# A change to a kernel

A Trainium2 kernel in Tile. Each change is traced through the code before it is run; then its result is given, and at the end why.

## The inputs

The reference program's inputs, by name, type and shape:

~~~text
L0_attn_x: float32 [2, 2048, 256]
L0_attn_means: float32 [8, 256]
L0_attn_prompt_weight: float32 [16, 256]
L0_attn_x_proj_weight: float32 [64, 256]
L0_attn_dt_projs_weight: float32 [256, 32]
L0_attn_dt_projs_bias: float32 [256]
L0_attn_A_logs: float32 [256, 16]
L0_attn_Ds: float32 [256]
L0_ffn_w_gate: float32 [256, 8]
L0_ffn_w1: float32 [8, 256, 512]
L0_ffn_w3: float32 [8, 256, 512]
L0_ffn_w2: float32 [8, 512, 256]
~~~

## The kernel

This version passes the check below. Parts that the changes do not touch are left out, as marked.

~~~python
from contextlib import ExitStack
import concourse.bass as bass
import concourse.tile as tile
from concourse import mybir
from concourse._compat import with_exitstack
from concourse.ap import dram_disjoint_views
from concourse.masks import make_identity, make_upper_triangular
F32 = mybir.dt.float32
BF16 = mybir.dt.bfloat16
I32 = mybir.dt.int32
AF = mybir.ActivationFunctionType
ALU = mybir.AluOpType
AX = mybir.AxisListType
PSUM = bass.MemoryType.PSUM
DRAM = bass.MemoryType.DRAM
P = 128
CH = 512
LN_EPS = 1e-5
NORM_EPS_SQ = 1e-24
LOWEST = -3.0e38
@with_exitstack
def scan_moe_kernel(
    ctx: ExitStack,
    tc: tile.TileContext,
    x: bass.AP,
    choosers: bass.AP,
    prompt_wT: bass.AP,
    x_proj_wT: bass.AP,
    dt_wT: bass.AP,
    dt_bias: bass.AP,
    a_logs: bass.AP,
    ds_: bass.AP,
    w_up: bass.AP,
    w_down: bass.AP,
    out: bass.AP,
):
    nc = tc.nc
    B, L, D = x.shape
    E = w_up.shape[0]
    K = choosers.shape[2] - E
    NS = prompt_wT.shape[1]
    R = dt_wT.shape[0]
    H = w_down.shape[2] * P // D
    J = L // P
    ND = D // P
    NH = H // P
    NCH = L // CH
    JC = CH // P
    XP = R + 2 * NS
    TS = P
    NT = (2 * B * L - E) // TS + E
    SH = 4
    MID = (E + 1) / 2
    HC = CH // 2
    BJ = B * J
    assert K == E == 8 and R == 32 and L % CH == 0 and H == CH
    NQ = 4
    Q = NS // NQ
    G = P // Q
    assert Q * G == P and G == 32
    cst = ctx.enter_context(tc.tile_pool(name="cst", bufs=1))
    lst = ctx.enter_context(tc.tile_pool(name="lst", bufs=4))
    pre = ctx.enter_context(tc.tile_pool(name="pre", bufs=4))
    prep = ctx.enter_context(tc.tile_pool(name="prep", bufs=2))
    scn = ctx.enter_context(tc.tile_pool(name="scn", bufs=2))
    ffn = ctx.enter_context(tc.tile_pool(name="ffn", bufs=2))
    ps_s = ctx.enter_context(tc.tile_pool(name="ps_s", bufs=1, space=PSUM))
    ps_t = ctx.enter_context(tc.tile_pool(name="ps_t", bufs=2, space=PSUM))
    ps_h = ctx.enter_context(tc.tile_pool(name="ps_h", bufs=1, space=PSUM))
    ps_m = ctx.enter_context(tc.tile_pool(name="ps_m", bufs=2, space=PSUM))
    front = ctx.enter_context(ExitStack())
    tok = front.enter_context(tc.tile_pool(name="tok", bufs=8))
    sml = front.enter_context(tc.tile_pool(name="sml", bufs=1))
    dram = ctx.enter_context(tc.tile_pool(name="dram", bufs=1, space=DRAM))
    w_row = cst.tile([P, NT], I32, name="w_row")
    line_of = [cst.tile([P, J], I32, name=f"line_of{b}") for b in range(B)]
    token_of = cst.tile([P, NT], I32, name="token_of")
    first = [cst.tile([K, NCH], F32, name=f"first{b}") for b in range(B)]
    ROWS = B * L + TS
    xn_d = dram.tile([ROWS, D + SH], F32, name="xn")
    out_rows = out.rearrange("b l d -> (b l) d")
    bc_d = [
        [dram.tile([2 * NS, CH], F32, name=f"bc{b}_{c}") for c in range(NCH)] for b in range(B)
    ]
    traced = nc.cur_bb.bb.instructions
    start_of_order = len(traced)
    def keep_order(instructions):
        order = {}
        for ins in instructions:
            if ins.engine in order:
                tc.add_manual_dep(ins, order[ins.engine].name, behind, reason="in the order of the text")
            order[ins.engine] = ins
    KE = K + E
    chosen_by = cst.tile([P, ND, KE], F32, name="chosen_by")
# ... lines 95 to 97 left out
    def load_x(b: int, j0: int, pool=tok):
        xt = pool.tile([P, JC, D + SH], F32, tag="tok", name="xt")
        nc.sync.dma_start(xt[:, :, 0:D], x_rows[b][:, j0 : j0 + JC, :])
        return xt
    xts = [load_x(b, j0) for b in range(B) for j0 in range(0, J, JC)]
    ident = cst.tile([P, P], F32, name="ident")
    make_identity(nc, ident)
    for xt in xts:
        nc.gpsimd.memset(xt[:, :, D:], 0.0)
    before = cst.tile([P, P], F32, name="before")
    make_upper_triangular(nc, before, val=1.0, diag=False)
    ones = cst.tile([P, P], F32, name="ones")
    nc.vector.memset(ones, 1.0)
    mask = cst.tile([P, G], F32, name="mask")
    nc.vector.tensor_reduce(mask, ident.rearrange("p (t n) -> p t n", n=Q), AX.X, ALU.add)
    idx_l = sml.tile([P, BJ, K], F32, name="idx_l")
    nc.gpsimd.iota(
        idx_l, pattern=[[0, BJ], [1, K]], base=-K, channel_multiplier=0,
        allow_small_or_imprecise_dtypes=True,
    )
    BK = B * K
    idx_m = sml.tile([P, BK, J], F32, name="idx_m")
    nc.gpsimd.iota(
        idx_m.rearrange("p (b k) j -> p b k j", b=B), pattern=[[0, B], [1, K], [0, J]], base=-K,
        channel_multiplier=0, allow_small_or_imprecise_dtypes=True,
    )
    keep = sml.tile([P, BK, J], F32, name="keep")
    nc.vector.memset(keep, 1.0)
    nc.vector.memset(keep[:, :, 0:1], 0.0)
    keep2 = sml.tile([P, E, BJ], F32, name="keep2")
    nc.vector.memset(keep2, 1.0)
    nc.vector.memset(keep2[:, :, 0:1], 0.0)
    idx_t = cst.tile([P, NT], F32, name="idx_t")
    nc.gpsimd.iota(
        idx_t, pattern=[[1, NT]], base=0, channel_multiplier=0,
        allow_small_or_imprecise_dtypes=True,
    )
    LC = 8
    idx_p = cst.tile([P, P, LC], BF16, name="idx_p")
    nc.gpsimd.iota(
        idx_p, pattern=[[1, P], [0, LC]], base=0, channel_multiplier=0,
        allow_small_or_imprecise_dtypes=True,
    )
    part_p = cst.tile([P, B], F32, name="part_p")
    nc.gpsimd.iota(
        part_p, pattern=[[P, B]], base=0, channel_multiplier=1, allow_small_or_imprecise_dtypes=True
    )
    part_j = cst.tile([P, J], BF16, name="part_j")
    nc.gpsimd.iota(
        part_j, pattern=[[1, J]], base=1, channel_multiplier=0, allow_small_or_imprecise_dtypes=True
    )
    spare = cst.tile([P, 1], F32, name="spare")
    nc.gpsimd.iota(
        spare, pattern=[[0, 1]], base=B * L + 1, channel_multiplier=1,
        allow_small_or_imprecise_dtypes=True,
    )
    zero = cst.tile([P, D + SH], F32, name="zero")
    nc.vector.memset(zero, 0.0)
    te8 = cst.tile([P, NT], F32, name="te8")
    n_used = cst.tile([P, 1], I32, name="n_used")
    row_p = cst.tile([P, 1], F32, name="row_p")
    nc.gpsimd.iota(
        row_p, pattern=[[0, 1]], base=0, channel_multiplier=1, allow_small_or_imprecise_dtypes=True
    )
    NW = 3
    w13_sb = [cst.tile([P, 2 * ND * H], F32, name=f"w13_{i}") for i in range(NW - 1)]
    w2_sb = [cst.tile([P, NH * D], F32, name=f"w2_{i}") for i in range(NW - 1)]
    at = cst.tile([K, CH], F32, name="at")
    nc.gpsimd.iota(
        at, pattern=[[1, CH]], base=0, channel_multiplier=0, allow_small_or_imprecise_dtypes=True
    )
    begins = cst.tile([K, NCH], F32, name="begins")
    nc.gpsimd.iota(
        begins, pattern=[[-CH, NCH]], base=0, channel_multiplier=0,
        allow_small_or_imprecise_dtypes=True,
    )
    pwT = cst.tile([P, ND, NS], F32, name="pwT")
    nc.sync.dma_start(pwT, prompt_wT.rearrange("(h p) s -> p h s", p=P))
    xpT = cst.tile([P, ND, XP], F32, name="xpT")
    nc.sync.dma_start(xpT, x_proj_wT.rearrange("(h p) c -> p h c", p=P))
    dtT = cst.tile([XP + R, D], F32, name="dtT")
    for t in range(2):
        nc.sync.dma_start(dtT[t * XP : t * XP + R, :], dt_wT)
    bias = cst.tile([P, ND], F32, name="bias")
    nc.sync.dma_start(bias, dt_bias)
    drow = cst.tile([P, D], F32, name="drow")
    nc.sync.dma_start(drow, ds_.partition_broadcast(P))
    na = cst.tile([P, ND, NS], F32, name="na")
    nc.sync.dma_start(na, a_logs)
    nc.sync.dma_start(xn_d[B * L :, :], zero)
    def rsqrt(r, v, shape):
        guess = sml.tile(shape, I32, tag="rs_g", name="rs_g")
        nc.vector.tensor_scalar(guess, v[:].bitcast(I32), 1, None, ALU.logical_shift_right)
        nc.vector.tensor_scalar(
            r[:].bitcast(I32), guess, -1.0, float(0x5F3759DF), ALU.mult, ALU.add
        )
        t = sml.tile(shape, F32, tag="rs_t", name="rs_t")
        for _ in range(3):
            nc.vector.scalar_tensor_tensor(t, v, -0.5, r, ALU.mult, ALU.mult)
            nc.vector.tensor_mul(t, t, r)
            nc.vector.scalar_tensor_tensor(r, t, 1.5, r, ALU.add, ALU.mult)
    sq = sml.tile([P, ND, K], F32, tag="sq_m", name="sq_m")
    nc.vector.tensor_mul(sq, chosen_by[:, :, 0:K], chosen_by[:, :, 0:K])
    pk = ps_m.tile([P, KE + K], F32, tag="m", name="pk")
# ... lines 202 to 205 left out
    chooser = cst.tile([P, ND, G], F32, name="chooser")
    nc.vector.memset(chooser, 0.0)
    nc.vector.scalar_tensor_tensor(
        chooser[:, :, 0:KE], pk[:, 0:KE].unsqueeze(1).to_broadcast([P, ND, KE]), -1.0 / D, chosen_by, ALU.mult,
        ALU.add,
    )
    m_len = sml.tile([P, K], F32, tag="m_len", name="m_len")
    nc.vector.tensor_scalar_max(m_len, pk[:, KE:], NORM_EPS_SQ)
    m_scale = sml.tile([P, K], F32, tag="m_scale", name="m_scale")
    rsqrt(m_scale, m_len, [P, K])
    def small_weights():
        cp = cst.tile([K, XP], F32, name="cp")
        nc.vector.memset(cp, 0.0)
        differ = cst.tile([P, ND, K], F32, name="differ")
        nc.vector.tensor_copy(differ[:, :, 0:1], chosen_by[:, :, 0:1])
        nc.vector.tensor_sub(differ[:, :, 1:], chosen_by[:, :, 1:K], chosen_by[:, :, 0 : K - 1])
        pc = ps_m.tile([K, NS], F32, tag="m", name="pc")
# ... lines 223 to 228 left out
        nc.vector.tensor_scalar_mul(na, na, -1.0)
        return cp
    def over(v, last_dim):
        return v.unsqueeze(2).to_broadcast([P, v.shape[1], last_dim])
    def first_of_max(v, m, i):
        n = v.shape[1]
        nc.vector.tensor_reduce(m, v, AX.X, ALU.max)
        c = sml.tile([P, n, K], F32, tag="fm_c", name="fm_c", bufs=2)
        nc.vector.tensor_tensor(c, v, over(m, K), ALU.is_equal)
        nc.vector.tensor_mul(c, c, idx_l[:, 0:n, :])
        nc.vector.tensor_reduce(i, c, AX.X, ALU.min)
    def list_tokens(place, of_batch, width: int, tag: str, factors, between=()):
        n = place.shape[1]
        lo_hi = []
        for what, op, by in (("lo", ALU.bitwise_and, P - 1), ("hi", ALU.logical_shift_right, 7)):
            v = lst.tile([P, n], I32, tag=f"{tag}i", name="v", bufs=1)
            nc.vector.tensor_scalar(v, place, by, None, op)
            f = lst.tile([P, n], BF16, tag=f"{tag}{what}", name="f", bufs=1)
            nc.vector.tensor_copy(f, v)
            lo_hi.append(f)
        lo, hi = lo_hi
        pl = ps_m.tile([P, 2, width], F32, tag="m", name="pl")
        for m in range(n // LC):
            own = slice(m * LC, (m + 1) * LC)
            one, num = factors(width)
            nc.vector.tensor_tensor(
                one, idx_p, lo[:, own].unsqueeze(1).to_broadcast([P, P, LC]), ALU.is_equal
            )
            nc.vector.tensor_tensor(
                num[:, 2], idx_p[:, 0:width, :], hi[:, own].unsqueeze(1).to_broadcast([P, width, LC]),
                ALU.is_equal,
            )
            b = of_batch[m]
            j0 = m * LC % J
            nc.scalar.activation(num[:, 0], num[:, 2], AF.Copy, scale=part_p[:, b : b + 1])
            nc.vector.tensor_mul(
                num[:, 1], num[:, 2],
                part_j[:, j0 : j0 + LC].unsqueeze(1).to_broadcast([P, width, LC]),
            )
            for i in range(LC):
                nc.tensor.matmul(
                    pl, lhsT=one[:, :, i], rhs=num[:, 0:2, :, i],
                    start=m == 0 and i == 0, stop=m == n // LC - 1 and i == LC - 1,
                )
            if m < len(between):
                between[m]()
        by_p = lst.tile([P, width], F32, tag=f"{tag}h", name="by_p", bufs=1)
        nc.vector.tensor_scalar_mul(by_p, pl[:, 0, :], float(J))
        tokens = lst.tile([P, width], F32, tag=f"{tag}t", name="tokens", bufs=1)
        nc.vector.tensor_add(tokens, by_p, pl[:, 1, :])
        return tokens
    def front_factors(width: int):
        one = tok.tile([P, P, LC], BF16, tag="tok", name="one")
        num = tok.tile([P, 3, width, LC], BF16, tag="tok", name="num")
        return one, num
    def late_factors(width: int):
        one = lst.tile([P, P, LC], BF16, tag="one", name="one", bufs=1)
        num = lst.tile([P, 3, width, LC], BF16, tag="num", name="num", bufs=1)
        return one, num
    by_chooser = [ps_h.tile([P, CH], F32, tag=f"h{b}", name="by_chooser") for b in range(B)]
    scores = [ps_s.tile([P, JC, JC, G], F32, tag=f"y{b}", name="scores") for b in range(B)]
    st = sml.tile([P, BJ, 6], F32, tag="st", name="st")
    xTs = {}
    def take_stats(k: int):
        for i in range(JC):
            nc.vector.bn_stats(st[:, k * JC + i, :], xts[k][:, i, 0:D])
    def turn_rows(k: int):
        xTs[k] = prep.tile([P, ND, CH], F32, tag="du" if k % 2 else "dl", name="xT")
        for h in range(ND):
            pool, tag = ((ps_m, "m"), (ps_t, "t"))[h]
            pt = pool.tile([P, JC, P], F32, tag=tag, name="pt_x")
            for i in range(JC):
                nc.tensor.transpose(pt[:, i, :], xts[k][:, i, h * P : (h + 1) * P], ident)
            nc.scalar.copy(xTs[k][:, h, :], pt.rearrange("p i t -> p (i t)"))
    def score(ks):
        for h in range(ND):
            for k in ks:
                b, r0 = k * JC // J, k % (J // JC) * G
                nc.tensor.matmul(
                    by_chooser[b][r0 : r0 + G, :], lhsT=chooser[:, h, :], rhs=xTs[k][:, h, :],
                    start=h == 0, stop=h == ND - 1,
                )
    def turn_scores(b: int):
        scT = scn.tile([P, CH], F32, tag="ht", name="scT", bufs=4)
        nc.scalar.copy(scT, by_chooser[b])
        for i in range(JC):
            nc.tensor.transpose(scores[b][:, :, i, :], scT[:, i * P : (i + 1) * P], ident)
    def of_batch(b: int):
        return scores[b].rearrange("p a i c -> p (a i) c")
    def find_norm():
        nm = sml.tile([P, BJ], F32, tag="nm", name="nm")
        nc.vector.tensor_add(nm, st[:, :, 1], st[:, :, 4])
        nc.vector.tensor_scalar_mul(nm, nm, -0.5)
        df = sml.tile([P, BJ], F32, tag="df", name="df")
        nc.vector.tensor_sub(df, st[:, :, 1], st[:, :, 4])
        nc.vector.tensor_mul(df, df, df)
        ve = sml.tile([P, BJ], F32, tag="ve", name="ve")
# ... lines 326 to 328 left out
        rstd = sml.tile([P, BJ], F32, tag="rstd", name="rstd")
        rsqrt(rstd, ve, [P, BJ])
        nr = sml.tile([P, BJ], F32, tag="nr", name="nr")
        nc.vector.tensor_mul(nr, nm, rstd)
        return nm, rstd, nr
    def normalize(k: int, on_act: bool):
        for i in range(JC):
            j = k * JC + i
            row = xts[k][:, i, 0:D]
            if on_act:
                nc.scalar.activation(
# ... lines 340 to 346 left out
        nc.sync.dma_start(
            xn_d[b * L : (b + 1) * L, :].rearrange("(p j) d -> p j d", j=J)[:, j0 : j0 + JC, :],
            xts[k],
        )
    def count_members():
        sc = sml.tile([P, BJ, K], F32, tag="sc", name="sc")
        for b in range(B):
            nc.vector.tensor_tensor(
                sc[:, b * J : (b + 1) * J, :], of_batch(b)[:, :, 0:K],
                m_scale.unsqueeze(1).to_broadcast([P, J, K]), ALU.mult,
            )
        bm = sml.tile([P, BJ], F32, tag="bm", name="bm")
        bk = sml.tile([P, BJ], F32, tag="bk", name="bk")
        first_of_max(sc, bm, bk)
        oh = sml.tile([P, BK, J], F32, tag="both", name="oh")
        nc.vector.tensor_tensor(
            oh.rearrange("p (b k) j -> p b k j", b=B), idx_m.rearrange("p (b k) j -> p b k j", b=B),
            bk.rearrange("p (b j) -> p b j", b=B).unsqueeze(2).to_broadcast([P, B, K, J]),
            ALU.is_equal,
        )
        cum = sml.tile([P, BK, J], F32, tag="cum2", name="cum")
# ... lines 368 to 371 left out
        tot = sml.tile([P, BK], F32, tag="tot", name="tot")
        nc.vector.tensor_copy(tot, cum[:, :, J - 1])
        return oh, cum, tot
    def sort_tokens(oh, cum, tot):
        pn = ps_m.tile([P, 2 * BK + B], F32, tag="m", name="pn")
# ... lines 377 to 383 left out
        cnt = sml.tile([P, BK], F32, tag="cnt", name="cnt")
        nc.vector.tensor_copy(cnt, pn[:, BK : 2 * BK])
        base = sml.tile([P, BK], F32, tag="base", name="base")
        for b in range(B):
            own = slice(b * K, (b + 1) * K)
            nc.vector.tensor_tensor_scan(
                base[:, own], ones[:, 0:K], cnt[:, own], 0.0, ALU.mult, ALU.add
            )
        nc.vector.tensor_sub(base, base, cnt)
        nc.vector.scalar_tensor_tensor(base, base, -1.0, pn[:, 0:BK], ALU.add, ALU.add)
        cntT = sml.tile([K, B], F32, tag="cntT", name="cntT")
        nc.vector.tensor_copy(cntT, pn[0:K, 2 * BK : 2 * BK + B])
        po = ps_m.tile([K, B], F32, tag="m", name="po")
        nc.tensor.matmul(po, lhsT=before[0:K, 0:K], rhs=cntT, start=True, stop=True)
        fst = sml.tile([K, B], F32, tag="fst", name="fst")
        nc.vector.tensor_copy(fst, po)
        nc.vector.tensor_tensor(cum, cum, over(base, J), ALU.add)
        nc.vector.tensor_mul(cum, cum, oh)
        posf = sml.tile([P, BJ], F32, tag="posf", name="posf")
# ... lines 403 to 406 left out
        pos = cst.tile([P, BJ], I32, name="pos")
        nc.vector.tensor_copy(pos, posf)
        for b in range(B):
            nc.vector.tensor_scalar(first[b], begins, fst[:, b : b + 1], None, ALU.add)
        return pos
    def list_rows(b: int, pos):
        own = slice(b * J, (b + 1) * J)
        tokens = list_tokens(
            pos[:, own], [b] * (J // LC), J, "s", late_factors
        )
        nc.vector.tensor_scalar(line_of[b], tokens, -1.0, None, ALU.add)
    lg = sml.tile([P, BJ, E], F32, tag="lg", name="lg")
    oh_e = sml.tile([P, 2, BJ, E], F32, tag="oh", name="oh_e")
    best = [sml.tile([P, BJ], F32, tag=f"best{i}", name="best") for i in range(2)]
    which = [sml.tile([P, BJ], F32, tag=f"which{i}", name="which") for i in range(2)]
    both = sml.tile([P, E, BJ], F32, tag="both", name="both")
# ... lines 423 to 440 left out
    def route():
# ... lines 442 to 444 left out
        cum = sml.tile([P, E, BJ], F32, tag="cum2", name="cum2")
# ... lines 446 to 449 left out
        tot = sml.tile([P, E], F32, tag="tot2", name="tot2")
        nc.vector.tensor_copy(tot, cum[:, :, BJ - 1])
        pn = ps_m.tile([P, 2 * E], F32, tag="m", name="pn2")
# ... lines 453 to 455 left out
        n_i = sml.tile([P, E], I32, tag="n_i", name="n_i")
# ... lines 457 to 460 left out
        nt = sml.tile([P, E], F32, tag="nt", name="nt")
        nc.vector.tensor_copy(nt, n_i)
        end = sml.tile([P, E], F32, tag="end", name="end")
        nc.vector.tensor_tensor_scan(end, ones[:, 0:E], nt, 0.0, ALU.mult, ALU.add)
        base = sml.tile([P, E], F32, tag="base2", name="base2")
# ... lines 466 to 469 left out
        at = sml.tile([P, 2, BJ, E], F32, tag="at", name="at_slot")
        for i in range(2):
            nc.vector.tensor_mul(at[:, i], oh[:, i], cum.rearrange("p e j -> p j e"))
        sf = sml.tile([P, 2, BJ], F32, tag="sf", name="sf")
        nc.vector.tensor_reduce(sf, at, AX.X, ALU.add)
        slot = sml.tile([P, 2 * BJ], I32, tag="slot", name="slot")
        nc.vector.tensor_copy(slot, sf.rearrange("p i j -> p (i j)"))
        def find_weights():
            ge = sml.tile([P, NT, E], F32, tag="ge", name="ge")
# ... lines 479 to 481 left out
            te = sml.tile([P, NT], F32, tag="te", name="te")
# ... lines 483 to 486 left out
            held = sml.tile([P, NT], F32, tag="held", name="held")
# ... lines 488 to 494 left out
        def find_shares():
            share = sml.tile([P, BJ, SH], F32, tag="share", name="share")
# ... lines 497 to 518 left out
        none = sml.tile([P, NT], F32, tag="none", name="none")
        nc.vector.tensor_scalar(none, tokens, 0.0, spare, ALU.is_equal, ALU.mult)
        nc.vector.scalar_tensor_tensor(token_of, tokens, -1.0, none, ALU.add, ALU.add)
    def gather_scan(b: int, c: int):
        xs = pre.tile([P, JC, D + SH], F32, tag="tok", name="xs")
        for i in range(JC):
            q = c * JC + i
            nc.gpsimd.indirect_dma_start(
                out=xs[:, i, :], out_offset=None, in_=xn_d,
                in_offset=bass.IndirectOffsetOnAxis(ap=line_of[b][:, q : q + 1], axis=0),
            )
        return xs
    class Piece:
        def __init__(self, b: int, c: int):
            self.b, self.c = b, c
            self.zs, self.ys, self.bts = [None] * NQ, [None] * ND, [None] * NQ
        def gather(self):
            self.xs = gather_scan(self.b, self.c)
        def turn(self, h: int):
            if h == 0:
                self.u = pre.tile([P, ND, CH], F32, tag="tok", name="u")
            pt = ps_m.tile([P, JC, P], F32, tag="m", name="pt_u")
            for i in range(JC):
                nc.tensor.transpose(pt[:, i, :], self.xs[:, i, h * P : (h + 1) * P], ident)
            nc.scalar.copy(self.u[:, h, :], pt.rearrange("p i t -> p (i t)"))
        def find_members(self):
            b, c = self.b, self.c
            self.member = scn.tile([K, CH], F32, tag="member", name="member", bufs=1)
            nc.vector.tensor_scalar(self.member, at, first[b][:, c : c + 1], None, ALU.is_ge)
        def project(self, h: int):
            if h == 0:
                self.px = ps_m.tile([2 * XP, HC], F32, tag="m", name="px")
            for t in range(2):
                nc.tensor.matmul(
                    self.px[t * XP : (t + 1) * XP, :], lhsT=xpT[:, h, :],
                    rhs=self.u[:, h, t * HC : (t + 1) * HC], start=h == 0, stop=False,
                )
        def end_projection(self):
            for t in range(2):
                nc.tensor.matmul(
                    self.px[t * XP : (t + 1) * XP, :], lhsT=cp,
                    rhs=self.member[:, t * HC : (t + 1) * HC], start=False, stop=True,
                )
            self.xd = prep.tile([2 * XP, HC], F32, tag="xd", name="xd")
# ... lines 563 to 568 left out
        def load_z(self, q: int):
            z = scn.tile([P, CH // G, G], F32, tag=f"z{q}", name="z", bufs=1)
            rows = bc_d[self.b][self.c][NS + q * Q : NS + (q + 1) * Q, :]
            nc.sync.dma_start(
                z.rearrange("p a t -> p (a t)"),
                rows.unsqueeze(0).to_broadcast([G, Q, CH]),
            )
            self.zs[q] = z
        def mask_z(self, q: int):
            z = self.zs[q]
            nc.vector.tensor_mul(z, z, mask.unsqueeze(1).to_broadcast([P, CH // G, G]))
        def load_b(self, q: int, parts: int = 1):
            bt = scn.tile([P, Q, CH], F32, tag="b", name="bt")
            n = Q // parts
            for i in range(0, Q, n):
                nc.sync.dma_start(
                    bt[:, i : i + n, :],
                    bc_d[self.b][self.c][q * Q + i : q * Q + i + n, :].partition_broadcast(P),
                )
            self.bts[q] = bt
        def size_products(self):
            self.pd = [ps_m.tile([P, ND, HC], F32, tag="m", name="pd") for _ in range(2)]
            for h in range(ND):
                for t in range(2):
                    nc.tensor.matmul(
                        self.pd[t][:, h, :], lhsT=dtT[t * XP : t * XP + R, h * P : (h + 1) * P],
                        rhs=self.xd[t * XP : t * XP + R, :], start=True, stop=True,
                    )
        def size(self):
            self.size_products()
            self.step_size(0)
            self.step_size(1)
        def step_size(self, t: int):
            if t == 0:
                self.e = pre.tile([P, ND, CH], F32, tag="tok", name="e")
                self.r = pre.tile([P, ND, CH], F32, tag="tok", name="r")
            own = slice(t * HC, (t + 1) * HC)
            for h in range(ND):
                for to, f in ((self.e, AF.Abs), (self.r, AF.Relu)):
                    nc.scalar.activation(to[:, h, own], self.pd[t][:, h, :], f, bias=bias[:, h : h + 1])
        def decay_of_one(self, h: int):
            if h == 0:
                self.w = scn.tile([P, ND, CH], F32, tag="w", name="w", bufs=1)
            nc.scalar.activation(self.e[:, h, :], self.e[:, h, :], AF.Exp, scale=-1.0)
            nc.scalar.activation(self.w[:, h, :], self.e[:, h, :], AF.Identity, bias=ones[:, 0:1])
        def log(self):
            self.dl = prep.tile([P, ND, CH], F32, tag="dl", name="dl")
            nc.scalar.activation(self.dl, self.w, AF.Ln)
        def series(self, i: int):
            if i == 0:
                nc.vector.scalar_tensor_tensor(
                    self.e, self.w, 1.0, self.e, ALU.subtract, ALU.subtract
                )
            elif i == 1:
                nc.vector.tensor_sub(self.r, self.r, self.e)
            elif i == 2:
                nc.vector.tensor_add(self.dl, self.dl, self.r)
            else:
                self.du = prep.tile([P, ND, CH], F32, tag="du", name="du")
                nc.vector.tensor_mul(self.du, self.dl, self.u)
        def size_first(self):
            self.size_products()
            self.e = pre.tile([P, ND, CH], F32, tag="tok", name="e")
            self.r = pre.tile([P, ND, CH], F32, tag="tok", name="r")
            self.w = scn.tile([P, ND, CH], F32, tag="w", name="w", bufs=1)
            self.dl = prep.tile([P, ND, CH], F32, tag="dl", name="dl")
            self.du = prep.tile([P, ND, CH], F32, tag="du", name="du")
# ... lines 636 to 653 left out
                    self.e[:, h, :], self.w[:, h, :], 1.0, self.e[:, h, :], ALU.subtract, ALU.subtract
                )
                nc.vector.tensor_sub(self.r[:, h, :], self.r[:, h, :], self.e[:, h, :])
            for h in range(ND):
                nc.vector.tensor_add(self.dl[:, h, :], self.dl[:, h, :], self.r[:, h, :])
                nc.vector.tensor_mul(self.du[:, h, :], self.dl[:, h, :], self.u[:, h, :])
        def weigh_rows(self):
            rows = self.xs[:, :, 0:D]
            nc.vector.tensor_mul(rows, rows, drow.unsqueeze(1).to_broadcast([P, JC, D]))
        def add_weighted(self):
            add_rows(
                [
                    (line_of[self.b][:, self.c * JC + i : self.c * JC + i + 1], self.xs[:, i, 0:D])
                    for i in range(JC)
                ],
            )
        def take_sums(self, h: int):
            if h == 0:
                self.yt = late.tile([P, JC, D], F32, tag="yt", name="yt", bufs=2)
            nc.scalar.copy(self.yt[:, :, h * P : (h + 1) * P], self.ys[h])
        def take_block(self, h: int, i: int):
            nc.scalar.copy(self.yt[:, i, h * P : (h + 1) * P], self.ys[h][:, i, :])
        def add_block(self, i: int, first: bool):
            q = self.c * JC + i
            add_rows([(line_of[self.b][:, q : q + 1], self.yt[:, i, :])], again=not first)
        def add_sums(self):
            add_rows(
                [
                    (line_of[self.b][:, self.c * JC + i : self.c * JC + i + 1], self.yt[:, i, :])
                    for i in range(JC)
                ],
            )
    carry = cst.tile([P, NQ, ND, Q], F32, name="carry")
    class Step:
        def __init__(self, piece: Piece, q: int, h: int):
            self.piece, self.q, self.h = piece, q, h
            self.da, self.bu, self.ht = [None] * Q, [None] * Q, [None] * JC
        def decay(self, i: int):
            n = self.q * Q + i
            self.da[i] = scn.tile([P, CH], F32, tag="da", name="da", bufs=6)
            nc.scalar.activation(
                self.da[i], self.piece.dl[:, self.h, :], AF.Exp, scale=na[:, self.h, n : n + 1]
            )
        def feed(self, i: int):
            self.bu[i] = scn.tile([P, CH], F32, tag="bu", name="bu", bufs=3)
            nc.vector.tensor_mul(
                self.bu[i], self.piece.du[:, self.h, :], self.piece.bts[self.q][:, i, :]
            )
        def scan(self, i: int):
            p, q, h = self.piece, self.q, self.h
            if i == 0:
                self.hs = late.tile([P, CH, Q], F32, tag="hs", name="hs", bufs=3)
            start = carry[:, q, h, i : i + 1] if p.c else 0.0
            nc.vector.tensor_tensor_scan(
                self.hs[:, :, i], self.da[i], self.bu[i], start, ALU.mult, ALU.add
            )
        def keep_last(self):
            if self.piece.c < NCH - 1:
                nc.scalar.copy(carry[:, self.q, self.h, :], self.hs[:, CH - 1, :])
        def turn(self, i: int):
            pt = ps_t.tile([P, P // G, P], F32, tag="t", name="pt_s")
            for j in range(P // G):
                t0 = i * P + j * G
                nc.tensor.transpose(
                    pt[:, j, :], self.hs[:, t0 : t0 + G, :].rearrange("p t n -> p (t n)"), ident
                )
            self.ht[i] = scn.tile([P, P // G, P], F32, tag="ht", name="ht", bufs=4)
            nc.scalar.copy(self.ht[i], pt)
        def contract(self, i: int):
            p, q = self.piece, self.q
            if q == 0 and i == 0:
                p.ys[self.h] = ps_s.tile([P, JC, P], F32, tag=f"y{self.h}", name=f"y{self.h}")
            for j in range(P // G):
                nc.tensor.matmul(
                    p.ys[self.h][j * G : (j + 1) * G, i, :],
                    lhsT=p.zs[q][:, i * (P // G) + j, :], rhs=self.ht[i][:, j, :],
                    start=q == 0 and i == 0, stop=q == NQ - 1, skip_group_check=True,
                )
    after = mybir.DependencyInfo(mybir.DependencyClass.Sync, mybir.DependencyReason.DATA)
    behind = mybir.DependencyInfo(mybir.DependencyClass.NoSync, mybir.DependencyReason.DATA)
    adding, earlier = [], []
    def wait_for_adds(ins):
        for other in adding:
            tc.add_manual_dep(ins, other.name, after, reason="rows added")
    def add_rows(parts, again: bool = False):
        if again:
            now = list(adding)
            adding[:] = earlier
        else:
            now = []
            earlier[:] = adding
        for numbers, rows in parts:
            ins = nc.gpsimd.indirect_dma_start(
                out=out_rows, out_offset=bass.IndirectOffsetOnAxis(ap=numbers, axis=0),
                in_=rows, in_offset=None, compute_op=ALU.add, bounds_check=B * L - 1, oob_is_err=False,
            ).ins
            for other in now:
                tc.declare_no_dep(ins, other, reason="different rows")
            wait_for_adds(ins)
            now.append(ins)
        adding[:] = now
    up_rows = w_up.rearrange("e p c -> (e p) c")
    down_rows = w_down.rearrange("e p c -> (e p) c")
    class Tile:
        def __init__(self, t: int):
            self.t = t
        def fetch(self, to, rows):
            nc.gpsimd.indirect_dma_start(
                out=to[self.t % NW], out_offset=None, in_=rows,
                in_offset=bass.IndirectOffsetOnAxis(ap=w_row[:, self.t : self.t + 1], axis=0),
                bounds_check=E * P - 1, oob_is_err=False,
            )
        def load_up(self):
            self.fetch(w13_sb, up_rows)
        def load_down(self):
            self.fetch(w2_sb, down_rows)
        def load_rows(self):
            self.xg = ffn.tile([P, D + SH], F32, tag="xg", name="xg_sb", bufs=4)
            nc.gpsimd.indirect_dma_start(
                out=self.xg, out_offset=None, in_=xn_d,
                in_offset=bass.IndirectOffsetOnAxis(ap=token_of[:, self.t : self.t + 1], axis=0),
            )
        def turn(self):
            xg = self.xg
            pt = ps_m.tile([P, ND, P], F32, tag="m", name="pt_g")
            for h in range(ND):
                nc.tensor.transpose(pt[:, h, :], xg[:, h * P : (h + 1) * P], ident)
            self.xT = ffn.tile([P, ND, TS], F32, tag="xT", name="xT")
            nc.scalar.copy(self.xT, pt)
            self.own = ffn.tile([P, 1], F32, tag="own", name="own", bufs=6)
            nc.scalar.activation(
                self.own, xg[:, D : D + 1], AF.Identity, bias=xg[:, D + 1 : D + 2],
                scale=te8[:, self.t : self.t + 1],
            )
        def up(self, i: int):
# ... lines 789 to 791 left out
            p = ps_h.tile([P, NH, TS], F32, tag=f"h{i}", name=f"p{i}_ps")
# ... lines 793 to 798 left out
            if i == 0:
                self.p1 = p
                self.s = ffn.tile([P, NH, TS], F32, tag="t", name="t_sb")
# ... lines 802 to 804 left out
        def silu(self):
            nc.vector.scalar_tensor_tensor(self.s, self.s, 1.0, self.p1, ALU.add, ALU.mult)
        def gate(self):
            self.g = ffn.tile([P, NH, TS], F32, tag="g", name="g")
            nc.vector.scalar_tensor_tensor(self.g, self.s, 0.5, self.p3, ALU.mult, ALU.mult)
        def down(self):
            w2 = w2_sb[self.t % NW].rearrange("p (f d) -> p f d", f=NH)
            py = ps_m.tile([P, D], F32, tag="m", name="py")
            for f in range(NH):
                nc.tensor.matmul(
                    py, lhsT=self.g[:, f, :], rhs=w2[:, f, :], start=f == 0, stop=f == NH - 1
                )
            yo = ffn.tile([P, D], F32, tag="yo", name="yo", bufs=3)
            nc.scalar.activation(yo, py, AF.Copy, scale=self.own)
            add_rows([(token_of[:, self.t : self.t + 1], yo)])
    pieces = [Piece(b, c) for b in range(B) for c in range(NCH)]
    tiles = [Tile(t) for t in range(NT)]
    n_x = len(xts)
    acc_rows = [(out_rows[r : r + CH, :], x.rearrange("b l d -> (b l) d")[r : r + CH, :]) for r in range(0, B * L, CH)]
    def begin_sums(k: int):
        nc.sync.dma_start(*acc_rows[k])
    for k in range(n_x):
        take_stats(k)
        turn_rows(k)
        if k % 2 == 0 and k:
            score((k - 2, k - 1))
        if k == n_x // 2:
            turn_scores(0)
        if k < n_x // 2:
            begin_sums(k)
    score((n_x - 2, n_x - 1))
    turn_scores(1)
    nm, rstd, nr = find_norm()
    for k in range(n_x - 1):
        normalize(k, True)
    for b in range(B):
# ... lines 841 to 845 left out
    list_rows(0, pos)
    pieces[0].gather()
    cp = small_weights()
    for k in range(n_x // 2, n_x):
        begin_sums(k)
    front.close()
    late = ctx.enter_context(tc.tile_pool(name="late", bufs=1))
    w13_sb.append(late.tile([P, 2 * ND * H], F32, name=f"w13_{NW - 1}"))
    w2_sb.append(late.tile([P, NH * D], F32, name=f"w2_{NW - 1}"))
    tiles[NW - 1].load_up()
    tiles[NW - 1].load_down()
    NSUB = Q
    steps = [Step(p, q, h) for p in pieces for q in range(NQ) for h in range(ND)]
    SP_ = NQ * ND
    later = {}
    now = 0
    def vector_work(t: int):
        for when in sorted(later):
            later[when] = [(u, do) for u, do in later[when] if u > t or do()]
    def part_up(t: int, i: int):
        def do():
            vector_work(t - 1)
            tiles[t].up(i)
            later.setdefault(now + 2, []).append((t, tiles[t].silu if i == 0 else tiles[t].gate))
            if i == 1 and t + NW < n_dealt:
                tiles[t + NW].load_up()
        return do
    def part_down(t: int):
        def do():
            if t + 2 < n_dealt:
                turn_tile(t + 2)
            vector_work(t)
            tiles[t].down()
            if t + NW < n_dealt:
                tiles[t + NW].load_down()
        return do
    def turn_tile(t: int):
        tiles[t].turn()
        if t + NW < n_dealt:
            tiles[t + NW].load_rows()
    N_LAST = 3
# ... lines 887 to 890 left out
            jobs += [part_up(t, 0), part_up(t, 1)]
        if t > 0:
            jobs.append(part_down(t - 1))
    turn_tile(0)
    turn_tile(1)
    p = pieces[0]
    lead = [
        [], [p.find_members], [], [lambda: p.turn(0), lambda: p.turn(1)],
        [lambda: p.project(0), lambda: p.project(1), p.end_projection, lambda: p.load_b(0, Q), p.size_first,
         *(lambda q=q: p.load_z(q) for q in range(NQ))],
        [], [],
    ]
    ahead = len(lead)
    for n, more in enumerate(lead):
        jobs[n]()
        for do in more:
            do()
        now += 1
        for _, do in later.pop(now, []):
            do()
    for i in range(Q):
        steps[0].decay(i)
    steps[0].feed(0)
    given = ahead
    n_places = NSUB * (len(steps) - 1)
    plan = {}
    n_all = NSUB * (len(steps) + 1)
    on_pe, on_dve = [0.0] * n_all, [0.0] * n_all
    behind_down = []
    def size_now():
        while behind_down and (given % 3 == 2 or given == len(jobs)):
            behind_down.pop(0)()
    def at_place(step: int, place: int, do, pe: float = 0.0, dve: float = 0.0):
        step, place = step + place // NSUB, place % NSUB
        plan.setdefault((step, place), []).append(do)
        on_pe[step * NSUB + place] += pe
        on_dve[step * NSUB + place] += dve
    for n, p in enumerate(pieces):
        s0 = n * SP_
        for q in range(1, NQ):
            at_place(max(s0 + 2 * q - 3, 0), NSUB - 1 if n or q > 1 else 0, lambda p=p, q=q: p.load_b(q))
        if n:
            s1 = s0 - SP_
            at_place(max(s1 - 1, 0), 1 if n > 1 else 0, p.gather)
            at_place(s1 + 3, 2, lambda p=p: behind_down.append(p.size), 1.1)
            for h in range(ND):
                at_place(s1 + 1, 2 + h, lambda p=p, h=h: p.turn(h), 0.5)
                at_place(s1 + 2, 1 + 2 * h, lambda p=p, h=h: p.project(h), 0.55)
                at_place(s1, 18 + 2 * h, lambda p=p, h=h: p.decay_of_one(h))
            at_place(s1, 23, p.log)
            for i, place in enumerate((23, 24, 26, 28)):
                at_place(s1, place, lambda p=p, i=i: p.series(i), 0.0, 1.1)
            at_place(s1 + 2, 0, p.find_members, 0.0, 0.5)
            at_place(s1 + 3, 0, p.end_projection, 0.55)
            for q, load, use in ((0, 16, 22), (1, 20, 27), (2, 29, 33), (3, 37, 41)):
                at_place(s1, load, lambda p=p, q=q: p.load_z(q))
                at_place(s1, use, lambda p=p, q=q: p.mask_z(q), 0.0, 0.6)
            at_place(s1 + 5, NSUB - 1, lambda p=p: p.load_b(0))
            at_place(s1 + 2, 2, p.weigh_rows, 0.0, 1.1)
            at_place(s1 + 3, 0, p.add_weighted)
        s2 = s0 + SP_
        at_place(s2, 0, lambda p=p: p.take_sums(0))
        if n + 1 < len(pieces):
            at_place(s2, 3, lambda p=p: p.take_sums(1))
            at_place(s2 + 1, 0, p.add_sums)
    at_place(0, 1, pieces[0].weigh_rows, 0.0, 1.1)
    at_place(0, 3, pieces[0].add_weighted)
    at_place(1, 1, lambda: pieces[0].mask_z(0), 0.0, 0.6)
    at_place(2, 3, lambda: list_rows(1, pos), 2.5, 4.0)
    for q in range(1, NQ):
        at_place(2 * q - 1, 2, lambda q=q: pieces[0].mask_z(q), 0.0, 0.6)
    for n in range(NSUB * len(steps)):
        on_dve[n] += 1.75
        if n >= NSUB:
            on_pe[n] += (0.0, 0.9, 0.9, 1.1)[n % NSUB]
    PART, PART_DVE = 2.05, 0.5
# ... lines 967 to 969 left out
    for k in range(len(steps)):
        step = steps[k]
        before_ = steps[k - 1] if k else None
        for i in range(NSUB):
            if i + 1 < NSUB:
# ... lines 975 to 978 left out
            if before_:
                if i == 0:
                    before_.keep_last()
                elif i < 3:
                    before_.turn(2 * i - 2)
                    before_.turn(2 * i - 1)
                else:
                    for n in range(JC):
# ... lines 987 to 1017 left out
    with tc.If(used > n_dealt):
        for t in tiles[n_dealt:]:
            t.load_up()
            t.load_down()
            t.load_rows()
            t.turn()
            t.up(0)
            t.silu()
# ... lines 1026 to 1030 left out
    for do in ends:
        do()
    last_step, p = steps[-1], pieces[-1]
    for i in range(JC):
        last_step.turn(i)
        if i:
            last_step.contract(i - 1)
# ... lines 1038 to 1040 left out
    p.take_block(ND - 1, JC - 1)
    p.add_block(JC - 1, False)
    keep_order(nc.cur_bb.bb.instructions[start_of_order:])
def kernel(
# ... lines 1045 to 1047 left out
):
# ... lines 1049 to 1051 left out
    def columns(v):
        v = np.asarray(v)
        return v.reshape(-1, P, *v.shape[1:]).swapaxes(0, 1)
    def rows(w):
        w = np.asarray(w)
        return w.reshape(w.shape[0], -1, P, w.shape[2]).swapaxes(1, 2).reshape(w.shape[0], P, -1)
    ins = {
        "x": L0_attn_x,
        "choosers": columns(np.concatenate([np.asarray(L0_attn_means).T, np.asarray(L0_ffn_w_gate)], axis=1)),
        "prompt_wT": np.asarray(L0_attn_prompt_weight).T,
        "x_proj_wT": np.asarray(L0_attn_x_proj_weight).T,
        "dt_wT": np.asarray(L0_attn_dt_projs_weight).T,
        "dt_bias": columns(L0_attn_dt_projs_bias),
        "a_logs": columns(L0_attn_A_logs),
        "ds": np.asarray(L0_attn_Ds)[None],
        "w_up": np.concatenate([rows(L0_ffn_w1), rows(L0_ffn_w3)], axis=2),
        "w_down": rows(L0_ffn_w2),
    }
    ins = {f"in_{k}_dram": np.ascontiguousarray(v) for k, v in ins.items()}
    nc = bacc.Bacc("TRN2", target_bir_lowering=False, num_devices=1)
    args = [
        nc.dram_tensor(k, v.shape, mybir.dt.from_np(v.dtype), kind="ExternalInput").ap()
# ... lines 1074 to 1076 left out
    args.append(nc.dram_tensor("out_0_dram", shape, F32, kind="ExternalOutput").ap())
    with tile.TileContext(nc) as tc:
        scan_moe_kernel(tc, *args)
    r = run_bass_kernel_spmd(nc, [ins], core_ids=[0])
    return r.results[0]["out_0_dram"]
~~~

## The check

Each version is built for the chip and then run in the instruction-level simulator with its race detector on. The run must end, and the outputs must be finite and agree with the reference within bounds. A version can fail by a data race, a semaphore race, a deadlock, NaN or inf, wrong values, a read of memory that it has not written, or a refusal by the build. The simulator fills memory that was never written with NaN and refuses most reads of bytes that still belong to an earlier tile. Tile gives a tile its slot at its first write; tiles of one tag take their slots in the order in which the code first writes them, while other ready work may be reordered; a deadlock over slots is found when the kernel is built.

## Change 1, to the kernel above

~~~diff
--- before.py
+++ after.py
@@ -68,8 +68,9 @@
     ps_t = ctx.enter_context(tc.tile_pool(name="ps_t", bufs=2, space=PSUM))
     ps_h = ctx.enter_context(tc.tile_pool(name="ps_h", bufs=1, space=PSUM))
     ps_m = ctx.enter_context(tc.tile_pool(name="ps_m", bufs=2, space=PSUM))
+    rows_of = ctx.enter_context(ExitStack())
+    tok = rows_of.enter_context(tc.tile_pool(name="tok", bufs=9, side="right"))
     front = ctx.enter_context(ExitStack())
-    tok = front.enter_context(tc.tile_pool(name="tok", bufs=8))
     sml = front.enter_context(tc.tile_pool(name="sml", bufs=1))
     dram = ctx.enter_context(tc.tile_pool(name="dram", bufs=1, space=DRAM))
     w_row = cst.tile([P, NT], I32, name="w_row")
@@ -79,6 +80,7 @@
     ROWS = B * L + TS
     xn_d = dram.tile([ROWS, D + SH], F32, name="xn")
     out_rows = out.rearrange("b l d -> (b l) d")
+    out_lines = out.rearrange("b (n i) d -> (b n) (i d)", i=JC)
     bc_d = [
         [dram.tile([2 * NS, CH], F32, name=f"bc{b}_{c}") for c in range(NCH)] for b in range(B)
     ]
@@ -182,6 +184,8 @@
     nc.sync.dma_start(bias, dt_bias)
     drow = cst.tile([P, D], F32, name="drow")
     nc.sync.dma_start(drow, ds_.partition_broadcast(P))
+    lines = cst.tile([P, BJ // JC], I32, name="lines")
+    nc.gpsimd.iota(lines, pattern=[[L // JC, B], [1, J // JC]], base=0, channel_multiplier=J // JC)
     na = cst.tile([P, ND, NS], F32, name="na")
     nc.sync.dma_start(na, a_logs)
     nc.sync.dma_start(xn_d[B * L :, :], zero)
@@ -657,16 +661,6 @@
             for h in range(ND):
                 nc.vector.tensor_add(self.dl[:, h, :], self.dl[:, h, :], self.r[:, h, :])
                 nc.vector.tensor_mul(self.du[:, h, :], self.dl[:, h, :], self.u[:, h, :])
-        def weigh_rows(self):
-            rows = self.xs[:, :, 0:D]
-            nc.vector.tensor_mul(rows, rows, drow.unsqueeze(1).to_broadcast([P, JC, D]))
-        def add_weighted(self):
-            add_rows(
-                [
-                    (line_of[self.b][:, self.c * JC + i : self.c * JC + i + 1], self.xs[:, i, 0:D])
-                    for i in range(JC)
-                ],
-            )
         def take_sums(self, h: int):
             if h == 0:
                 self.yt = late.tile([P, JC, D], F32, tag="yt", name="yt", bufs=2)
@@ -702,7 +696,7 @@
         def scan(self, i: int):
             p, q, h = self.piece, self.q, self.h
             if i == 0:
-                self.hs = late.tile([P, CH, Q], F32, tag="hs", name="hs", bufs=3)
+                self.hs = states.tile([P, CH, Q], F32, tag="hs", name="hs")
             start = carry[:, q, h, i : i + 1] if p.c else 0.0
             nc.vector.tensor_tensor_scan(
                 self.hs[:, :, i], self.da[i], self.bu[i], start, ALU.mult, ALU.add
@@ -735,7 +729,7 @@
     def wait_for_adds(ins):
         for other in adding:
             tc.add_manual_dep(ins, other.name, after, reason="rows added")
-    def add_rows(parts, again: bool = False):
+    def add_rows(parts, again: bool = False, to=out_rows, last: int = B * L - 1):
         if again:
             now = list(adding)
             adding[:] = earlier
@@ -744,8 +738,8 @@
             earlier[:] = adding
         for numbers, rows in parts:
             ins = nc.gpsimd.indirect_dma_start(
-                out=out_rows, out_offset=bass.IndirectOffsetOnAxis(ap=numbers, axis=0),
-                in_=rows, in_offset=None, compute_op=ALU.add, bounds_check=B * L - 1, oob_is_err=False,
+                out=to, out_offset=bass.IndirectOffsetOnAxis(ap=numbers, axis=0),
+                in_=rows, in_offset=None, compute_op=ALU.add, bounds_check=last, oob_is_err=False,
             ).ins
             for other in now:
                 tc.declare_no_dep(ins, other, reason="different rows")
@@ -821,6 +815,17 @@
     tiles = [Tile(t) for t in range(NT)]
     n_x = len(xts)
     acc_rows = [(out_rows[r : r + CH, :], x.rearrange("b l d -> (b l) d")[r : r + CH, :]) for r in range(0, B * L, CH)]
+    weighted = [tok.tile([P, JC, D + SH], F32, tag="tok", name="weighted"), *xts]
+    weighted = [t.rearrange("p i c -> p (i c)")[:, 0 : JC * D] for t in weighted]
+    def weigh_rows(k: int):
+        nc.vector.tensor_mul(
+            weighted[k].rearrange("p (i d) -> p i d", d=D), xts[k][:, :, 0:D],
+            drow.unsqueeze(1).to_broadcast([P, JC, D]),
+        )
+    def add_weighted():
+        add_rows(
+            [(lines[:, k : k + 1], weighted[k]) for k in range(n_x)], to=out_lines, last=B * L // JC - 1
+        )
     def begin_sums(k: int):
         nc.sync.dma_start(*acc_rows[k])
     for k in range(n_x):
@@ -894,9 +899,12 @@
     turn_tile(0)
     turn_tile(1)
     p = pieces[0]
+    def weigh(k: int):
+        return lambda: weigh_rows(k)
     lead = [
-        [], [p.find_members], [], [lambda: p.turn(0), lambda: p.turn(1)],
-        [lambda: p.project(0), lambda: p.project(1), p.end_projection, lambda: p.load_b(0, Q), p.size_first,
+        [weigh(0), weigh(1)], [p.find_members, weigh(2)], [weigh(3)],
+        [lambda: p.turn(0), lambda: p.turn(1), weigh(4)],
+        [weigh(5), weigh(6), weigh(7), lambda: p.project(0), lambda: p.project(1), p.end_projection, lambda: p.load_b(0, Q), p.size_first,
          *(lambda q=q: p.load_z(q) for q in range(NQ))],
         [], [],
     ]
@@ -908,6 +916,9 @@
         now += 1
         for _, do in later.pop(now, []):
             do()
+    add_weighted()
+    rows_of.close()
+    states = ctx.enter_context(tc.tile_pool(name="states", bufs=3, side="right"))
     for i in range(Q):
         steps[0].decay(i)
     steps[0].feed(0)
@@ -946,15 +957,11 @@
                 at_place(s1, load, lambda p=p, q=q: p.load_z(q))
                 at_place(s1, use, lambda p=p, q=q: p.mask_z(q), 0.0, 0.6)
             at_place(s1 + 5, NSUB - 1, lambda p=p: p.load_b(0))
-            at_place(s1 + 2, 2, p.weigh_rows, 0.0, 1.1)
-            at_place(s1 + 3, 0, p.add_weighted)
         s2 = s0 + SP_
         at_place(s2, 0, lambda p=p: p.take_sums(0))
         if n + 1 < len(pieces):
             at_place(s2, 3, lambda p=p: p.take_sums(1))
             at_place(s2 + 1, 0, p.add_sums)
-    at_place(0, 1, pieces[0].weigh_rows, 0.0, 1.1)
-    at_place(0, 3, pieces[0].add_weighted)
     at_place(1, 1, lambda: pieces[0].mask_z(0), 0.0, 0.6)
     at_place(2, 3, lambda: list_rows(1, pos), 2.5, 4.0)
     for q in range(1, NQ):
~~~

### Trace

**Step 1. The diff, hunk by hunk.**
- Pools: `tok` leaves `front` for a new stack `rows_of`, on side right, with 9 slots where there were 8.
- `out_lines`: a view of `out` with JC tokens per line.
- `lines`: an I32 iota in `cst`, [P, BJ // JC].
- `Piece.weigh_rows` and `Piece.add_weighted` are removed.
- `scan`: `hs` comes from a pool `states`.
- `add_rows`: gains `to` and `last`.
- `weighted`: one fresh `tok` tile followed by views of `xts`; new `weigh_rows(k)` and `add_weighted()`.
- `lead`: eight `weigh` calls are placed in it.
- After the lead: `add_weighted()`, `rows_of.close()`, then `states` opens with bufs=3.
- The plan loses its weigh and add entries.

**Step 2. Sizes.** `by_chooser` and `scores` take tags h0, h1 and y0, y1 per batch, and `(ps_m, ps_t)[h]` gives ND = 2, so D = 256. `weigh(0)` to `weigh(7)` fit n_x = 8 with two batches, so J = 16, L = 2048, BJ = 32, JC = 4. NT = (8192 - 8) // 128 + 8 = 71. A `tok` slot is 4 × 260 × 4 = 4160 bytes.

**Step 3. Do the line numbers hit the right tokens?** `lines` has pattern [[512, 2], [1, 4]] and multiplier 4, so column k holds 512·(k // 4) + k % 4 + 4p. The `xn_d` store uses `"(p j) d -> p j d"`, so token p·16 + 4·(k % 4) + i of batch b sits at `xts[k][p, i]`, and that token's line is 512b + 4p + k % 4. For k = 0, p = 0 this is 0; for k = 5, p = 1 it is 517; for k = 7, p = 127 it is 1023. The bound `last` is 2·2048 // 4 - 1 = 1023. All lines are distinct, which the Trainium skill requires of one scatter, and different k never share a line, so `declare_no_dep` within the group is true.

**Step 4. Is the sum the same?** The removed code scaled gathered `xn_d` rows by `drow`; the new code scales the `xts` rows that were stored to `xn_d`. `normalize` is partly left out, but its last printed lines store `xts[k]`. The sum over tokens is unchanged, since each token has one scan position.

**Step 5. Does the shifted write destroy rows still needed?** `weighted[k]` for k ≥ 1 is `xts[k-1]`. `weigh_rows(3)` reads `xts[3]` and writes `xts[2]`, whose rows `weigh_rows(2)` has already read. The calls run 0, 1 | 2 | 3 | 4 | 5, 6, 7, ascending, each on VectorE. Source and target are different tiles, so the strides 260 and 256 cannot collide inside one instruction. The stores to `xn_d` are readers of the tile, and Tile orders the overwrite after them. No loss here.

**Step 6. Legality and order of the adds.** The accumulating DMA is issued from gpsimd, as the Trainium skill demands for accumulation. `begin_sums` writes `out` earlier in the text, and `out_lines` is a view of the same tensor. `wait_for_adds` ties each add to the preceding `adding` list, so tile adds issued during the lead come first and later adds wait on these. `drow` and `lines` are written before any lead job. This part stands.

**Step 7. Who else takes a slot of tag "tok" in pool `tok`?** The printed users are `load_x` (8 tiles), the fresh `weighted` tile, and `front_factors`: `one = tok.tile([P, P, LC], BF16, tag="tok", ...)` and `num = tok.tile([P, 3, width, LC], BF16, tag="tok", ...)`. The diff does not touch `front_factors`. `list_rows` passes `late_factors`. The other list is the one that yields `tokens` for `token_of`, at the end of `route`; its call is in left-out lines. `front_factors` has no other printed caller. Its `num` at width 71 is 3·71·8·2 = 3408 bytes, which fits the slot of 4160 bytes.

**Step 8. When does `route` run?** It allocates from `sml`, which lives in `front`, and `front.close()` stands before the lead. So `route` precedes every `weigh` in the text. `keep_order` also chains each engine's instructions in text order, so VectorE cannot run `weigh_rows(0)` before the `tensor_tensor` that writes `one` in `route`.

**Step 9. Slots before the change.** The last accessor of `xts[k]` was within the front (normalisation, store). Those eight slots came free without anything later than `route`, and `one` and `num` reused them.

**Step 10. Slots after the change, at m = 0 of that list.** Eight slots hold `xts[0..7]`, now live until `weigh_rows` and until `add_weighted` reads `weighted[1..7]`; even `xts[7]` is read by `weigh_rows(7)`. The ninth slot is free, because the fresh `weighted` tile is claimed only at its first write, in `weigh_rows(0)`. The `tensor_tensor` into `one` takes slot nine. The next write, `num[:, 2]`, needs a tenth. `one` is freed only after the matmuls, which read `num`. Any `xts` slot is freed only after weigh work that comes later on VectorE, with `weigh_rows(0)` itself needing a slot for a tile first written after `num`. Nothing can release a slot, so this is a closed cycle: `num` waits on `xts`, `xts` on the weighing, the weighing on `num`.

**Step 11. Could the ninth buffer save it?** It covers one extra tile, but a pass of the loop needs `one` and `num` at once. It does not.

**Step 12. Remaining places.** `states` opens after `rows_of.close()` on the same side; `hs` keeps three slots, and `scan` first runs after that. `tok` now overlaps `late`: 9·4160 = 37440 bytes beside 12288 for the third weight pair plus 8192 for `yt`, with `hs` moved out. The total is not formed here.

**Step 13. Weighing.** The index arithmetic and the shifted overwrite hold. The slot cycle in step 10 is met while the kernel is built, on any schedule, provided the left-out call in `route` uses `front_factors`, the only place left for it. The forecast is a deadlock over the slots of `tok`.

Verdict before the run: it deadlocks (chance of passing: 10 in 100).

### Result

The version deadlocked.

~~~text
DeadlockException: Deadlock detected!
Tile num_536 (needed by I-538, InstTensorTensor from kernel.py::261) is waiting for a slot of tag 'tok' of pool 'tok' (bufs=9); all of that tag's slots are held by one_535, xt_110, xt_112, xt_114, xt_116, xt_118, xt_120, xt_122, xt_124.
If the tiles on a line above must be live at the same time, raise bufs= for their tag or give some of them another tag.
  line 1085, in kernel: with tile.TileContext(nc) as tc:
~~~

## Why change 1 failed

Another version passed the same check. Against the failing version:

~~~diff
--- before.py
+++ after.py
@@ -282,8 +282,8 @@
         nc.vector.tensor_add(tokens, by_p, pl[:, 1, :])
         return tokens
     def front_factors(width: int):
-        one = tok.tile([P, P, LC], BF16, tag="tok", name="one")
-        num = tok.tile([P, 3, width, LC], BF16, tag="tok", name="num")
+        one = scn.tile([P, P, LC], BF16, tag="da", name="one", bufs=6)
+        num = pre.tile([P, 3, width, LC], BF16, tag="tok", name="num")
         return one, num
     def late_factors(width: int):
         one = lst.tile([P, P, LC], BF16, tag="one", name="one", bufs=1)
@@ -906,7 +906,7 @@
         [lambda: p.turn(0), lambda: p.turn(1), weigh(4)],
         [weigh(5), weigh(6), weigh(7), lambda: p.project(0), lambda: p.project(1), p.end_projection, lambda: p.load_b(0, Q), p.size_first,
          *(lambda q=q: p.load_z(q) for q in range(NQ))],
-        [], [],
+        [add_weighted], [],
     ]
     ahead = len(lead)
     for n, more in enumerate(lead):
@@ -916,7 +916,6 @@
         now += 1
         for _, do in later.pop(now, []):
             do()
-    add_weighted()
     rows_of.close()
     states = ctx.enter_context(tc.tile_pool(name="states", bufs=3, side="right"))
     for i in range(Q):
~~~

The build stops over slots of tag `tok` in pool `tok`. The change keeps all eight `xts` tiles live past `route`: `weigh_rows(k)` reads `xts[k]`, and `add_weighted()` reads `weighted[1]` to `weighted[7]`, which are `xts[0]` to `xts[6]`. `front_factors`, left as it was, still draws two tiles from that tag, `one` and `num`.

Eight held by `xt_110` to `xt_124`, plus `one_535`, make nine, the whole of `bufs=9`. `num_536`, first written by the `tensor_tensor` into `num[:, 2]` (I-538), is the tenth. `one_535` goes free only after matmuls that also read `num`. An `xt` goes free only after weighing that stands later on VectorE, kept there by `keep_order`. So nothing can release a slot. The message names waiter and holders, and the code gives the order.

In the earlier kernel the same two `front_factors` lines were safe because the last printed accesses to `xts` were the normalisation and the stores to `xn_d`, both before the list.

The repair's `one = scn.tile(... tag="da" ...)` and `num = pre.tile(... tag="tok" ...)` take both out of the pool. `one` is 2048 bytes, as a `da` tile is, and `num` at width 71 is 3408 bytes against 4160. This cures the cycle. The other difference, `add_weighted` moved into the lead, still stands after `route` in the text and plays no part in it.

On a chip. The build stops while the instructions are being ordered, so no program exists and nothing reaches a chip.

The trace in hindsight. The forecast was right, and for the right cause. Step 10 decided it: nine slots, eight held by `xts` and one by `one`, with `num` the tenth, exactly as the message lists them. Step 7 supplied the untouched user, `front_factors`. Step 7, and the condition in step 13 on "the left-out call in `route`", rested on an unseen call; `one_535` holding a slot of pool `tok` and `num_536` waiting for one settle that `front_factors` was used. Step 9 rested partly on left-out lines of `normalize`, and step 4 likewise. Step 12 left the space total open; the passing version, which still has `bufs=9` and the same `states` pool, shows that it builds. The line arithmetic of step 3 is borne out by that pass too.

To carry over. When a change lengthens the life of tiles in a rotating tag, list every other user of that tag in the code between the old last access and the new one, helper functions included, and count the tiles that must be live at once against `bufs`.
